# A change to a kernel

A Trainium2 kernel in raw Bass. Each change is traced through the code before it is run; then its result is given, and at the end why.

## The reference

~~~python
import numpy as np
import jax
import jax.numpy as jnp
def _softmax(x, axis=-1):
    return jax.nn.softmax(x, axis=axis)
def _gelu(x):
    return jax.nn.gelu(x, approximate=True)
def _silu(x):
    return jax.nn.silu(x)
def _sigmoid(x):
    return jax.nn.sigmoid(x)
def _layernorm(x, axis=-1, eps=1e-5):
    m = jnp.mean(x, axis=axis, keepdims=True)
    v = jnp.var(x, axis=axis, keepdims=True)
    return (x - m) / jnp.sqrt(v + eps)
def _scatter_add(tgt, idx, src, axis=0):
    return tgt.at[idx].add(src)
def _segment_sum(src, seg, n):
    return jax.ops.segment_sum(src, seg, n)
kernel_name = 'mk_adj_preln_d1_adj_256_5315cd'
def setup_inputs(seed: int = 0):
    np.random.seed(seed)
    _w = jnp.asarray
    def _rec_inputs():
        import jax
        import jax.numpy as jnp
        _gk = jax.random.key(seed)
        x = -0.0005207 + 1.001 * jax.random.normal(jax.random.fold_in(_gk, 1), (8192, 256), jnp.float32)
        _a = jax.random.bernoulli(jax.random.fold_in(_gk, 2), 0.00390625, (8192, 8192))
        adj = _a.astype(jnp.int32)
        return x, adj
    x, adj = _rec_inputs()
    def _L0_gnn_setup():
        import jax, jax.numpy as jnp
        import numpy as np
        N, F_IN, F_OUT = (8192, 256, 256)
        ALPHA = 0.2
        NEG = -9000000000000000.0
        key = jax.random.key(seed)
        k1, k2, k3, k4, k5 = jax.random.split(key, 5)
        h = jax.random.normal(k1, (N, F_IN), dtype=jnp.float32)
        adj = jax.random.randint(k2, (N, N), 0, 2, dtype=jnp.int32)
        W_w = jax.random.normal(k3, (F_IN, F_OUT), dtype=jnp.float32) / np.sqrt(F_IN)
        W_b = jax.random.normal(k4, (F_OUT,), dtype=jnp.float32) * 0.01
        a = jax.random.normal(k5, (2 * F_OUT, 1), dtype=jnp.float32) / np.sqrt(2 * F_OUT)
        return {'h': h, 'adj': adj, 'W_w': W_w, 'W_b': W_b, 'a': a}
    _L0_gnn_all = _L0_gnn_setup()
    _L0_gnn_in = {k: v for k, v in _L0_gnn_all.items() if k in ('W_w', 'W_b', 'a', )}
    del _L0_gnn_all
    return {
        "x": x,
        "adj": adj,
        "L0_gnn_W_w": _L0_gnn_in["W_w"],
        "L0_gnn_W_b": _L0_gnn_in["W_b"],
        "L0_gnn_a": _L0_gnn_in["a"],
    }
def reference(x, adj, L0_gnn_W_w, L0_gnn_W_b, L0_gnn_a):
    import jax
    import jax.numpy as jnp
    def _L0_gnn_ref(h, adj, W_w, W_b, a):
        import jax, jax.numpy as jnp
        import numpy as np
        N, F_IN, F_OUT = (8192, 256, 256)
        ALPHA = 0.2
        NEG = -9000000000000000.0
        Wh = h @ W_w + W_b
        a1 = a[:F_OUT, 0]
        a2 = a[F_OUT:, 0]
        e = jax.nn.leaky_relu((Wh @ a1)[:, None] + (Wh @ a2)[None, :], negative_slope=ALPHA)
        attention = jnp.where(adj > 0, e, NEG)
        attention = jax.nn.softmax(attention, axis=1)
        h_prime = attention @ Wh
        return h_prime
    h = jnp.maximum(_layernorm(x, axis=-1), 0.0)
    x = x + _L0_gnn_ref(h, adj, L0_gnn_W_w, L0_gnn_W_b, L0_gnn_a)
    return x
_drawn_inputs = setup_inputs
def setup_inputs(seed=0):
    import zlib
    import numpy as np
    out = dict(_drawn_inputs(seed))
    spreads = {}
    factors = {'L0_gnn_W_b': 6.633}
    for name, (base, spread) in spreads.items():
        noise = np.random.default_rng([zlib.crc32(name.encode()), seed]).standard_normal(out[name].shape)
        drawn = base * np.exp(spread * noise) if base else spread * noise
        out[name] = jnp.asarray(drawn.astype(out[name].dtype))
    for name, factor in factors.items():
        out[name] = (out[name] * factor).astype(out[name].dtype)
    return out
~~~

## The kernel

This version passes the check below. Parts that the changes do not touch are left out, as marked.

~~~python
import concourse.bass as bass
from concourse import mybir
from contextlib import ExitStack
F32 = mybir.dt.float32
F16 = mybir.dt.float16
BF16 = mybir.dt.bfloat16
I32 = mybir.dt.int32
ALU = mybir.AluOpType
ACT = mybir.ActivationFunctionType
AX = mybir.AxisListType
RMAX = bass.bass_isa.ReduceOp.max
RADD = bass.bass_isa.ReduceOp.add
P = 128
QP = 32
NQ = P // QP
SLOPE = 0.2
# ... lines 17 to 22 stand in the diff
    F2 = F + 2
    SLOT = F2
    JQ = N // NQ
    NB = JQ // QP
    G = 8
    NG = NB // G
    R = 2 * P
    NSB = N // R
    NR = N // P
    SQ = NSB // NQ
# ... lines 33 to 38 stand in the diff
    adj_v = adj.rearrange("(s q r) (a g j) -> s a g r q j", q=R // QP, r=QP, a=NQ, g=NG)
    srow = nc.dram_tensor("neg_s_rows", [NQ, SQ * R], F32)
    srow_by_block = srow.ap().rearrange("a (w i) -> (a w) i", w=SQ)
    ctx = ExitStack()
    with ctx:
        def sb(name, shape, dt):
            return ctx.enter_context(nc.sbuf_tensor(name, shape, dt))
        def sem(name):
            return ctx.enter_context(nc.semaphore(name))
        X = sb("X", [P, NB, 4 * SLOT], F16)
        Xp = X[:, :, :].rearrange("p b (k f) -> p b k f", k=4)
# ... lines 50 to 52 left out
        wh = Xw[:, :, F2:F2 + F]
        wh_one = Xw[:, :, F2:F2 + F1]
        s_in = Xw[:, :, F2 + F]
        t_in = Xw[:, :, F2 + F1]
        flat_hi_0 = sb("flat_hi_0", [P, AHEAD, F2], F16)
        def flat_hi(b, first=False):
            return flat_hi_0[:, b, 0:F1] if first else Xp[:, b - AHEAD, 3, 0:F1]
        nat = sb("adj_rows", [P, 2, R // QP, G * QP], I32)
        rows16 = sb("adj_rows16", [P, 2, 4, G * QP, 2], BF16)
        cols16 = sb("adj_cols16", [P, G, R], BF16)
        side = sb("side", [P, G, R], BF16)
        masks = sb("masks", [P, 4, 2, G, R], BF16)
        neg_s = sb("neg_s", [P, R], F32)
        neg_s_stage = sb("neg_s_stage", [P, R], F32)
        part = sb("part", [P, 2, 2, F1], F32)
        xres = sb("xres", [P, 2, F], F32)
        res = sb("res", [P, 2, F], F32)
        den = sb("den", [P, 4, 2], F32)
        sum_wh = sb("sum_wh", [P, F], F32)
        t_j = sb("t_j", [P, NB], F32)
# ... lines 73 to 81 stand in the diff
            for d in shape:
                size *= d
            v = free[:, at:at + size]
            if len(shape) == 2:
                v = v.rearrange("p (a b) -> p a b", a=shape[0])
# ... lines 87 to 115 stand in the diff
        ps_hT, ps_wh = ps[0:2], ps[2:4]
        s_par = sem("params_loaded")
        s_x = [sem(f"x_loaded{k}") for k in range(NB // XG)]
        s_nat = [sem(f"adj_loaded{k}") for k in range(2)]
        s_srow = sem("neg_s_rows_stored")
        s_stage = sem("neg_s_staged")
# ... lines 122 to 156 stand in the diff
        s_relu = sem("adj_read")
        s_cast = sem("adj_cast")
# ... lines 159 to 161 left out
        s_ns = sem("neg_s_ready")
        s_mul = sem("half_unit_multiplied")
        s_ev = [sem(f"acc{e}_evacuated") for e in range(2)]
# ... lines 165 to 169 left out
        def _(sp):
# ... lines 171 to 179 left out
            def load_adj(sblk, g):
                for q in range(NQ):
                    sp.dma_start(nat[QP * q:QP * (q + 1), g % 2, :, :], adj_v[sblk, q, g]).then_inc(s_nat[g % 2], 16)
            def stage_neg_s(sblk):
                sp.dma_start(neg_s_stage[:, :], srow_by_block[bass.ds(sblk, 1), :].broadcast_to([P, R])).then_inc(s_stage, 16)
            def load_xres(sblk):
                sp.dma_start(xres[:, :, :], x_rows[sblk]).then_inc(s_xres, 16)
            def store(sblk):
                sp.dma_start(out_rows[sblk], res[:, :, :]).then_inc(s_out, 16)
            for g in range(NG):
                if g >= 2:
# ... lines 191 to 200 stand in the diff
                for g in range(NG):
                    sp.wait_ge(s_relu, 2 * NG * s + 2 * (g - 1))
                    load_adj(s, g)
                    if g == 0:
                        sp.wait_ge(s_ns, s)
                        stage_neg_s(s)
                    if g == 5:
                        sp.wait_ge(s_res, s)
                        store(s - 1)
                sp.wait_ge(s_out, 16 * s)
                load_xres(s)
            sp.wait_ge(s_res, NSB)
            store(NSB - 1)
            sp.wait_ge(s_out, 16 * NSB)
        @block.gpsimd
        def _(pool):
            nc.gpsimd.memset(ident[:, :], 0.0).then_inc(s_ident, 1)
# ... lines 218 to 254 stand in the diff
                    act.wait_ge(s_ht, b - 1)
                nc.scalar.activation(h[:, k, :], x_in[:, b, :], ACT.Relu, scale=rstd[:, bass.ds(b, 1)],
                                     bias=shift[:, bass.ds(b, 1)]).then_inc(s_h, 1)
            def copy_hT(b, k, first):
                act.wait_ge(s_ht, b + 1)
# ... lines 260 to 287 stand in the diff
                    act.wait_ge(s_tr, n - 1)
                for e in range(2):
                    nc.scalar.activation(rows16[:, g % 2, :, :, e], nat[:, g % 2, 4 * e:4 * e + 4, :],
                                         ACT.Relu).then_inc(s_relu, 1)
# ... lines 292 to 337 stand in the diff
                    if g == 1:
                        evacuate(s - 1)
            evacuate(NSB - 1)
        @block.vector
        def _(dve):
            steps = [0]
            def step(ins):
# ... lines 345 to 350 stand in the diff
                    step(nc.vector.tensor_tensor_reduce(out=prod[:, :], in0=Wx[:, k, 0:F], in1=a_row[:, n, :],
                                                        scale=1.0, scalar=0.0, op0=ALU.mult, op1=ALU.add,
                                                        accum_out=Wx[:, k, F + n:F + n + 1]))
            for n in range(2):
# ... lines 355 to 365 stand in the diff
                cols = slice(k * XG, (k + 1) * XG)
                dve.wait_ge(s_bn, (k + 1) * XG)
                for n in range(XG):
# ... lines 369 to 376 stand in the diff
                dve.wait_ge(s_norm, k + 1)
# ... lines 378 to 449 stand in the diff
                dve.wait_ge(s_m, 2 * n)
                src = rows16[:, g % 2].rearrange("p q j e -> p q (j e)").bitcast(I32)
                nc.vector.transpose(cols16[:, :, :].rearrange("p b i -> p (b i)").bitcast(I32)
                                    .rearrange("p (b q r) -> p q b r", b=G, q=4),
                                    src.rearrange("p q (b c) -> p q b c", b=G)).then_inc(s_tr, 1)
                if not first_use:
                    dve.wait_ge(s_mul, 2 * n - 6)
                for b in range(G):
                    col = slice(g * G + b, g * G + b + 1)
                    ins = nc.vector.tensor_scalar(side[:, b, :], neg_s[:, :], t_j[:, col], p_j[:, col],
                                                  ALU.is_lt, ALU.mult)
                ins.then_inc(s_side, 1)
                dve.wait_ge(s_tr, n + 1)
                dve.wait_ge(s_side, n + 1)
# ... lines 464 to 470 stand in the diff
                dve.wait_ge(s_hi2, b + 1)
                dve.wait_ge(s_lo1, b + 1)
                nc.vector.scalar_tensor_tensor(out=Xp[:, b, 2, 0:F1], in0=wh_one[:, b, :], scalar=c_j[:, 1, bass.ds(b, 1)],
                                               in1=flat_hi(b, first), op0=ALU.mult, op1=ALU.subtract).then_inc(s_X, 1)
            def finish(sblk):
                base = EPI * sblk
                for e in range(2):
                    dve.wait_ge(s_ev[e], 2 * sblk + 4)
                total = part[:, :, 0, :]
                nc.vector.tensor_tensor(total, part[:, :, 0, :], part[:, :, 1, :], ALU.add).then_inc(s_epi, 1)
# ... lines 481 to 486 left out
                nc.vector.reciprocal(den[:, 2, :], den[:, 1, :]).then_inc(s_epi, 1)
                dve.wait_ge(s_epi, base + 4)
                nc.vector.tensor_tensor(den[:, 3, :], den[:, 0, :], den[:, 2, :], ALU.mult).then_inc(s_epi, 1)
                dve.wait_ge(s_xres, 16 * sblk + 16)
                for e in range(2):
                    ins = nc.vector.scalar_tensor_tensor(out=res[:, e, :], in0=part[:, e, 0, 0:F], scalar=den[:, 2, e:e + 1],
                                                         in1=xres[:, e, :], op0=ALU.mult, op1=ALU.add)
                ins.then_inc(s_epi, 1)
                dve.wait_ge(s_epi, base + 6)
                for e in range(2):
                    ins = nc.vector.scalar_tensor_tensor(out=res[:, e, :], in0=sum_wh[:, :], scalar=den[:, 3, e:e + 1],
# ... lines 498 to 520 stand in the diff
                    unit_masks(NG * s + g, g, False)
# ... lines 522 to 525 left out
        def _(pe):
            pe.wait_ge(s_ident, 2)
            def transpose_h(b, k, first):
                pe.wait_ge(s_h, b + 1)
                if not first:
                    pe.wait_ge(s_hT, b - 1)
                for c in range(KF):
                    ins = nc.tensor.transpose(ps_hT[k][:, c * P:(c + 1) * P], h[:, k, c * P:(c + 1) * P], ident[:, :])
                ins.then_inc(s_ht, 1)
            def project(b, k, first):
                pe.wait_ge(s_hT, b + 1)
                if not first:
                    pe.wait_ge(s_wh, b - 1)
                for c in range(KF):
# ... lines 540 to 575 stand in the diff
                for g in range(NG):
                    pe.wait_ge(s_m, 2 * (NG * s + g + 1 - NG))
                    pe.wait_ge(s_X, G * (g + 1))
                    for e in range(2):
                        if g == 0:
                            pe.wait_ge(s_ev[e], 2 * s)
                        for b in range(G):
                            for k in range(2):
                                lhsT = masks[:, g % 4, k, b, :].rearrange("p (i e) -> p e i", e=2)[:, e, :]
                                c = g * G + b
                                parts = [Xp[:, c, 0, 0:F1], Xp[:, c, 1, 0:F1]] if k == 0 else \
                                    [flat_hi(c, c < AHEAD), Xp[:, c, 2, 0:F1]]
                                for n, rhs in enumerate(parts):
                                    ins = nc.tensor.matmul(acc[e][k][:, 0:F1], lhsT, rhs, start=(c == 0 and n == 0),
# ... lines 590 to 606 left out
~~~

## The check

Each version is built for the chip and then run in the instruction-level simulator with its race detector on. The run must end, and the outputs must be finite and agree with the reference within bounds. A version can fail by a data race, a semaphore race, a deadlock, NaN or inf, wrong values, a read of memory that it has not written, or a refusal by the build. The simulator fills memory that was never written with NaN and refuses most reads of bytes that still belong to an earlier tile. The race detector takes semaphore waits and drains, with what follows from them, as order. Queue order serves between TensorE's matmuls and transposes, except in the row-tile case below; on another engine it does not order a compute instruction's write after an earlier compute instruction's read, whatever the distance. It also counts as data races, when nothing orders them, two engines on one PSUM bank and 32-partition quadrant, reads included; two matmuls from different row tiles of one tiling mode into one bank and quadrant; and two Pool instructions in which different Q7 cores both read or both write the same 16 partitions, the cores being counted from each operand's start partition. A wait on an engine's compute instruction covers its earlier compute instructions. Most reads of SBUF or PSUM bytes last written under another tensor's name are refused, padding included.

## Change 1, to the kernel above

~~~diff
--- before.py
+++ after.py
@@ -17,6 +17,15 @@
 EPS = 1e-5
 EXPONENT = 0x7F800000
 HEADROOM = 2.0 ** 11
+def walk(eng, lo, hi, cuts, body):
+    edges = [lo] + [c for c in sorted(set(cuts)) if lo < c < hi] + [hi]
+    for at, until in zip(edges, edges[1:]):
+        yield at
+        if until - at == 1:
+            body(at, at)
+        else:
+            with eng.Fori(at, until) as pair:
+                body(pair, at)
 def gat_layer(nc, x, adj, W_w, W_b, a, out):
     N, F = x.shape
     F1 = F + 1
@@ -33,6 +42,11 @@
     KF = F // P
     XG = 16
     AHEAD = 3
+    NP = NB // 2
+    NK = NB // XG
+    GP = XG // 2
+    LAG = GP + 2
+    FIRSTS = [LAG, LAG + 1, LAG + 2]
     x_cols = x.rearrange("(a b c) f -> a c b f", a=NQ, b=NB)
     x_rows = x.rearrange("(s e m) f -> s m e f", e=2, m=P)
     out_rows = out.rearrange("(s e m) f -> s m e f", e=2, m=P)
@@ -73,9 +87,14 @@
         p_j = sb("p_j", [P, NB], F32)
         c_j = sb("c_j", [P, 2, NB], F32)
         uv = sb("uv", [P, 2, NR], F32)
-        ext = sb("ext", [P, 2], F32)
-        top = sb("top", [P, 2], F32)
+        ext = sb("ext", [P, 1], F32)
+        top = sb("top", [P, 1], F32)
         sc = sb("sc", [P, 12], F32)
+        power = sb("power", [P, XG + 2], F32)
+        sq = sc[:, 2:4]
+        norm_w, norm_wa2 = sc[:, 2:3], sc[:, 3:4]
+        wh_bound, x_bound, half_scale = sc[:, 4:5], sc[:, 6:7], sc[:, 7:8]
+        reach, t_min = sc[:, 5:6], sc[:, 8:9]
         free = masks[:, :, :, :, :].rearrange("p n k b r -> p (n k b r)").bitcast(F32)
         def carve(at, *shape):
             size = 1
@@ -87,29 +106,32 @@
             if len(shape) == 3:
                 v = v.rearrange("p (a b c) -> p a b c", a=shape[0], b=shape[1])
             return v, at + size
-        w_max = 4 * 2 * G * R // 2
+        SLOTW = 2 * G * R // 2
         a_row, at = carve(0, 2, F)
         prod, at = carve(at, F)
-        h, at = carve(at, 2, F)
-        hT, at = carve(at, 2, F)
         st, at = carve(at, XG, 6)
-        guard, at = carve(at, 2, NR)
         mv, at = carve(at, XG, 2)
         rstd, at = carve(at, NB)
         shift, at = carve(at, NB)
-        wh_sum, at = carve(at, 2, F)
-        ones, at = carve(at, P)
-        srow_sb, at = carve(at, SQ * R)
-        diag, at = carve(at, SQ * R)
         Wx, at = carve(at, KF, F2)
         bias, at = carve(at, F2)
-        ident, at = carve(at, P)
-        quad, at = carve(at, NQ)
         t_c, at = carve(at, NB)
         neg_sj, at = carve(at, NB)
         two_over_p, at = carve(at, NB)
+        assert at <= SLOTW
+        h, at = carve(SLOTW, 2, F)
+        hT, at = carve(at, 2, F)
+        ident, at = carve(at, P)
+        wh_sum, at = carve(at, 2, F)
+        ones, at = carve(at, P)
+        guard, at = carve(at, 2, NR)
         s_i, at = carve(at, NR)
-        assert at <= w_max, (at, w_max)
+        quad, at = carve(at, NQ)
+        assert at <= 2 * SLOTW
+        diag, at = carve(2 * SLOTW, SQ * R)
+        wsq, _ = carve(2 * SLOTW, KF, F2)
+        srow_sb, at = carve(3 * SLOTW, SQ * R)
+        assert at <= 4 * SLOTW
         acc = [[ctx.enter_context(nc.psum_tensor(f"acc{e}{k}", [P, 512], F32)) for k in range(2)]
                for e in range(2)]
         ps = [ctx.enter_context(nc.psum_tensor(f"ps{i}", [P, 512], F32)) for i in range(4)]
@@ -122,35 +144,39 @@
         s_xres = sem("xres_loaded")
         s_out = sem("out_stored")
         s_ident = sem("ident_step")
-        s_wsq = sem("w_squares_in_partition")
-        s_wsq_all = sem("w_squares_summed")
-        s_wnorm = sem("w_norm_ready")
+        s_wsq = sem("w_squares_ready")
+        s_wsq_ps = sem("w_squares_in_psum")
+        s_wsq_f = sem("w_squares_scaled")
+        s_wnorm = sem("w_norms_ready")
+        s_bound = sem("t_bound_ready")
+        s_reach = sem("reach_ready")
+        s_wsum_ps = sem("sum_wh_in_psum")
+        s_wsum = sem("sum_wh_ready")
+        s_ns0_ps = sem("first_neg_s_in_psum")
+        s_ext = sem("extremes_ready")
+        s_top = sem("extremes_of_all_ready")
+        s_uvx = sem("row_exponents_ready")
+        s_uv = sem("row_factors_ready")
+        s_chain = sem("vector_chain")
+        s_bn = sem("bn_step")
         s_var = sem("variance_ready")
-        s_std = sem("std_ready")
+        s_rstd = sem("rstd_ready")
         s_norm = sem("norm_factors_ready")
         s_diag = sem("diag_ready")
         s_srow_ps = sem("neg_s_rows_in_psum")
         s_scol_ps = sem("neg_s_columns_in_psum")
-        s_wsum_ps = sem("sum_wh_in_psum")
         s_srow_sb = sem("neg_s_rows_ready")
         s_si = sem("s_i_ready")
-        s_wsum = sem("sum_wh_ready")
-        s_ext = sem("extremes_ready")
-        s_top = sem("extremes_of_all_ready")
-        s_dt = sem("t_centred")
+        s_dt = sem("t_shifted")
         s_exp = sem("column_exps_ready")
-        s_uvx = sem("row_exponents_ready")
-        s_uv = sem("row_factors_ready")
         s_c = sem("column_factors_ready")
-        s_chain = sem("vector_chain")
-        s_bn = sem("bn_step")
         s_h = sem("h_ready")
         s_ht = sem("h_transposed")
         s_hT = sem("hT_ready")
         s_whp = sem("wh_in_psum")
         s_wh = sem("wh_ready")
         s_sum = sem("wh_summed")
-        s_hi1 = sem("steep_hi_ready")
+        s_hi1 = [sem(f"steep_hi_ready{k}") for k in range(2)]
         s_hi2 = sem("flat_hi_ready")
         s_lo1 = sem("steep_lo_ready")
         s_X = sem("X_ready")
@@ -191,10 +217,9 @@
                     sp.wait_ge(s_relu, 2 * (g - 1))
                 load_adj(0, g)
                 if g == 1:
-                    sp.wait_ge(s_srow_sb, 1)
+                    sp.wait_ge(s_srow_sb, NK)
                     sp.dma_start(srow.ap(), srow_sb[0:NQ, :]).then_inc(s_srow, 16)
                     sp.wait_ge(s_srow, 16)
-                    stage_neg_s(0)
                 if g == 6:
                     load_xres(0)
             with sp.Fori(1, NSB) as s:
@@ -218,37 +243,41 @@
             pool.wait_ge(s_ident, 1)
             nc.gpsimd.affine_select(out=ident[:, :], in_=ident[:, :], compare_op=ALU.not_equal, fill=1.0, base=0,
                                     pattern=[[-1, P]], channel_multiplier=1).then_inc(s_ident, 1)
-            pool.wait_ge(s_wsq, 1)
-            nc.gpsimd.partition_all_reduce(sc[:, 1:2], sc[:, 0:1], P, RADD).then_inc(s_wsq_all, 1)
-            def add_wh(b, k, first):
-                pool.wait_ge(s_wh, b + 1)
-                if first:
-                    nc.gpsimd.tensor_copy(wh_sum[:, k, :], wh[:, b, :]).then_inc(s_sum, 1)
-                else:
-                    pool.wait_ge(s_sum, b - 1)
-                    nc.gpsimd.tensor_tensor(wh_sum[:, k, :], wh_sum[:, k, :], wh[:, b, :], ALU.add).then_inc(s_sum, 1)
-            for k in range(2):
-                add_wh(k, k, True)
-            with pool.Fori(1, NB // 2) as pair:
-                for k in range(2):
-                    add_wh(2 * pair + k, k, False)
-            pool.wait_ge(s_ext, 1)
-            nc.gpsimd.partition_all_reduce(top[:, :], ext[:, :], P, RMAX).then_inc(s_top, 1)
-            pool.wait_ge(s_c, 1)
-            for b in range(NB):
-                nc.gpsimd.tensor_scalar(Xp[:, b, 0, 0:F1], wh_one[:, b, :], c_j[:, 0, b:b + 1], None,
-                                        ALU.mult).then_inc(s_hi1, 1)
+            nc.gpsimd.memset(power[:, 0:XG], -0.5).then_inc(s_ident, 1)
+            nc.gpsimd.memset(power[:, XG:XG + 2], 0.5).then_inc(s_ident, 1)
+            pool.wait_ge(s_wsq_f, 1)
+            nc.gpsimd.tensor_tensor(sq, sq, power[:, XG:XG + 2], ALU.pow).then_inc(s_wnorm, 1)
+            def root(k):
+                pool.wait_ge(s_var, k + 1)
+                v = rstd[:, k * XG:(k + 1) * XG]
+                nc.gpsimd.tensor_tensor(v, v, power[:, 0:XG], ALU.pow).then_inc(s_rstd, 1)
+            root(0)
+            for pair in range(NP + LAG):
+                if pair % GP == GP // 2 and pair < NP - GP:
+                    root(pair // GP + 1)
+                if pair < NP:
+                    for k in range(2):
+                        b = 2 * pair + k
+                        pool.wait_ge(s_wh, b + 1)
+                        if pair == 0:
+                            nc.gpsimd.tensor_copy(wh_sum[:, k, :], wh[:, b, :]).then_inc(s_sum, 1)
+                        else:
+                            pool.wait_ge(s_sum, b - 1)
+                            nc.gpsimd.tensor_tensor(wh_sum[:, k, :], wh_sum[:, k, :], wh[:, b, :], ALU.add).then_inc(s_sum, 1)
+                if pair == NP + 1:
+                    pool.wait_ge(s_ext, 1)
+                    nc.gpsimd.partition_all_reduce(top[:, :], ext[:, :], P, RMAX).then_inc(s_top, 1)
+                if pair >= LAG:
+                    b = 2 * (pair - LAG) + 1
+                    pool.wait_ge(s_c, b // XG + 1)
+                    nc.gpsimd.tensor_scalar(Xp[:, b, 0, 0:F1], wh_one[:, b, :], c_j[:, 0, b:b + 1], None,
+                                            ALU.mult).then_inc(s_hi1[1], 1)
         @block.scalar
         def _(act):
-            act.wait_ge(s_par, 16 * (KF + 3))
-            nc.scalar.activation(xres[:, :, :], Wx[:, :, 0:F], ACT.Square, accum_out=sc[:, 0:1]).then_inc(s_wsq, 1)
-            act.wait_ge(s_wsq_all, 1)
-            nc.scalar.activation(sc[:, 2:3], sc[:, 1:2], ACT.Sqrt, scale=float(F)).then_inc(s_wnorm, 1)
-            def std(k):
-                act.wait_ge(s_var, k + 1)
-                v = rstd[:, k * XG:(k + 1) * XG]
-                nc.scalar.activation(v, v, ACT.Sqrt).then_inc(s_std, 1)
-            std(0)
+            act.wait_ge(s_chain, 1 + 2 * KF)
+            nc.scalar.activation(wsq, Wx, ACT.Square).then_inc(s_wsq, 1)
+            act.wait_ge(s_wnorm, 1)
+            nc.scalar.activation(reach, norm_wa2, ACT.Exp, scale=2.0 * SLOPE).then_inc(s_reach, 1)
             act.wait_ge(s_norm, 1)
             def normalise(b, k, first):
                 if not first:
@@ -260,28 +289,33 @@
                 if not first:
                     act.wait_ge(s_whp, b - 1)
                 nc.scalar.copy(hT[:, k, :], ps_hT[k][:, 0:F]).then_inc(s_hT, 1)
-            normalise(0, 0, True)
-            normalise(1, 1, True)
-            copy_hT(0, 0, True)
-            normalise(2, 0, False)
-            copy_hT(1, 1, True)
-            def pairs(lo, hi):
-                with act.Fori(lo, hi) as pair:
-                    for k in range(2):
-                        normalise(2 * pair + k + 1, (k + 1) % 2, False)
-                        copy_hT(2 * pair + k, k, False)
-            at_pair = 1
-            for k in range(1, NB // XG):
-                turn = k * XG // 2
-                pairs(at_pair, turn - 2)
-                std(k)
-                pairs(turn - 2, turn - 1)
-                act.wait_ge(s_norm, k + 1)
-                at_pair = turn - 1
-            pairs(at_pair, NB // 2 - 1)
-            normalise(NB - 1, 1, False)
-            copy_hT(NB - 2, 0, False)
-            copy_hT(NB - 1, 1, False)
+            def exps(k):
+                act.wait_ge(s_dt, k + 1)
+                cols = slice(k * XG, (k + 1) * XG)
+                nc.scalar.activation(c_j[:, 0, cols], t_c[:, cols], ACT.Exp)
+                nc.scalar.activation(c_j[:, 1, cols], t_c[:, cols], ACT.Exp, scale=SLOPE)
+                nc.scalar.activation(p_j[:, cols], t_c[:, cols], ACT.Exp, scale=1.0 - SLOPE).then_inc(s_exp, 1)
+            def copy_s(k):
+                act.wait_ge(s_srow_ps, k + 1)
+                nc.scalar.copy(srow_sb[0:NQ, 512 * k:512 * (k + 1)], acc[1][0][0:NQ, :]).then_inc(s_srow_sb, 1)
+                if k == 0:
+                    act.wait_ge(s_ns0_ps, 1)
+                    nc.scalar.copy(neg_s[:, :], acc[1][1][:, 0:R]).then_inc(s_ns, 1)
+                if k == NK - 1:
+                    act.wait_ge(s_scol_ps, NK)
+                    s_cols = acc[0][0][:, 0:NR].rearrange("p (w e a) -> p a w e", e=2, a=NQ)
+                    for q in range(NQ):
+                        nc.scalar.mul(s_i[:, q * 2 * SQ:(q + 1) * 2 * SQ].rearrange("p (w e) -> p w e", e=2),
+                                      s_cols[:, q, :, :], -1.0).then_inc(s_si, 1)
+            def high_parts(q, at):
+                nc.scalar.mul(Xp[:, 2 * q, 0, 0:F1], wh_one[:, 2 * q, :],
+                              c_j[:, 0, bass.ds(2 * q, 1)]).then_inc(s_hi1[0], 1)
+                for k in range(2):
+                    b = 2 * q + k
+                    first = 2 * at + k < AHEAD
+                    if not first:
+                        act.wait_ge(s_X, b - AHEAD + 1)
+                    nc.scalar.mul(flat_hi(b, first), wh_one[:, b, :], c_j[:, 1, bass.ds(b, 1)]).then_inc(s_hi2, 1)
             def cast(n, g, first):
                 act.wait_ge(s_nat[g % 2], NQ * 8 * n + NQ * 8 * (2 - g % 2))
                 if not first:
@@ -292,46 +326,47 @@
                 act.wait_ge(s_relu, 2 * n + 2)
                 flat = rows16[:, g % 2].rearrange("p q j e -> p (q j e)")
                 nc.scalar.sign(flat, flat).then_inc(s_cast, 1)
-            act.wait_ge(s_srow_ps, 1)
-            for k in range(4):
-                ins = nc.scalar.copy(srow_sb[0:NQ, 512 * k:512 * (k + 1)], ps[k][0:NQ, :])
-            ins.then_inc(s_srow_sb, 1)
-            act.wait_ge(s_scol_ps, 1)
-            s_cols = acc[0][0][:, 0:NR].rearrange("p (w e a) -> p a w e", e=2, a=NQ)
-            for q in range(NQ):
-                ins = nc.scalar.mul(s_i[:, q * 2 * SQ:(q + 1) * 2 * SQ].rearrange("p (w e) -> p w e", e=2),
-                                    s_cols[:, q, :, :], -1.0)
-            ins.then_inc(s_si, 1)
-            act.wait_ge(s_wsum_ps, 1)
-            nc.scalar.copy(sum_wh[:, :], acc[0][1][:, 0:F]).then_inc(s_wsum, 1)
-            act.wait_ge(s_dt, 1)
-            nc.scalar.activation(c_j[:, 0, :], t_c[:, :], ACT.Exp)
-            nc.scalar.activation(c_j[:, 1, :], t_c[:, :], ACT.Exp, scale=SLOPE)
-            nc.scalar.activation(p_j[:, :], t_c[:, :], ACT.Exp, scale=1.0 - SLOPE)
-            nc.scalar.activation(sc[:, 6:7], sc[:, 5:6], ACT.Exp, scale=SLOPE).then_inc(s_exp, 1)
-            act.wait_ge(s_uvx, 1)
-            nc.scalar.activation(uv[:, :, :], uv[:, :, :], ACT.Exp).then_inc(s_uv, 1)
-            for g in range(2):
-                cast(g, g, True)
-            act.wait_ge(s_c, 1)
-            def high_part(b, first):
-                if not first:
-                    act.wait_ge(s_X, b - AHEAD + 1)
-                nc.scalar.mul(flat_hi(b, first), wh_one[:, b, :], c_j[:, 1, bass.ds(b, 1)]).then_inc(s_hi2, 1)
+            def turn(pair, at):
+                if at < NP:
+                    for k in range(2):
+                        if at + k < NP:
+                            normalise(2 * pair + k + 1, (k + 1) % 2, at == 0 and k == 0)
+                        copy_hT(2 * pair + k, k, at == 0)
+                if at >= LAG:
+                    high_parts(pair - LAG, at - LAG)
+            normalise(0, 0, True)
+            cuts = [1, NP - 1, NP, LAG + 4, NP + 4, NP + 7] + FIRSTS
+            for k in range(NK):
+                cuts += [k * GP - 1, (k + 1) * GP + 1, (k + 1) * GP + 2, (k + 1) * GP + 3]
+            for at in walk(act, 0, NP + LAG, cuts, turn):
+                k, due = at // GP, at % GP
+                if due == GP - 1 and k + 1 < NK:
+                    act.wait_ge(s_norm, k + 2)
+                if due == 1 and 1 <= k:
+                    exps(k - 1)
+                if due == 2 and 1 <= k:
+                    act.wait_ge(s_c, k)
+                if due == 3 and 1 <= k:
+                    copy_s(k - 1)
+                if at == LAG + 4:
+                    cast(0, 0, True)
+                    cast(1, 1, True)
+                if at == NP + 4:
+                    act.wait_ge(s_wsum_ps, 1)
+                    nc.scalar.copy(sum_wh[:, :], acc[0][1][:, 0:F]).then_inc(s_wsum, 1)
+                    act.wait_ge(s_uvx, 1)
+                    nc.scalar.activation(uv[:, :, :], uv[:, :, :], ACT.Exp).then_inc(s_uv, 1)
+                    cast(2, 2, False)
+                if at == NP + 7:
+                    cast(3, 3, False)
             def evacuate(sblk):
                 for e in range(2):
                     act.wait_ge(s_mul, 2 * NG * sblk + 2 * NG - 1 + e)
                     for k in range(2):
                         nc.scalar.mul(part[:, e, k, :], acc[e][k][:, 0:F1],
                                       uv[:, k, bass.ds(2 * sblk + e, 1)]).then_inc(s_ev[e], 1)
-            for g in range(NG):
-                if g == 0:
-                    for b in range(AHEAD + 1):
-                        high_part(b, b < AHEAD)
-                with act.Fori(g * G if g else AHEAD + 1, (g + 1) * G) as b:
-                    high_part(b, False)
-                if g + 2 < NG:
-                    cast(g + 2, g + 2, False)
+            for g in range(4, NG):
+                cast(g, g, False)
             with act.Fori(1, NSB) as s:
                 for g in range(NG):
                     cast(NG * s + g, g, False)
@@ -345,6 +380,7 @@
                 steps[0] += 1
                 ins.then_inc(s_chain, 1)
                 dve.wait_ge(s_chain, steps[0])
+            step(nc.vector.memset(ones, 1.0))
             dve.wait_ge(s_par, 16 * (KF + 3))
             for k in range(KF):
                 for n in range(2):
@@ -355,11 +391,18 @@
                 step(nc.vector.tensor_tensor_reduce(out=prod[:, :], in0=bias[:, 0:F], in1=a_row[:, n, :],
                                                     scale=1.0, scalar=0.0, op0=ALU.mult, op1=ALU.add,
                                                     accum_out=bias[:, F + n:F + n + 1]))
-            step(nc.vector.memset(ones[:, :], 1.0))
-            step(nc.vector.tensor_reduce(sc[:, 3:4], bias[:, 0:F], AX.X, ALU.max, apply_absolute_value=True))
+            step(nc.vector.tensor_reduce(wh_bound, bias[:, 0:F], AX.X, ALU.max, apply_absolute_value=True))
             step(nc.vector.memset(quad[:, :], 0.0))
             for q in range(NQ):
                 step(nc.vector.memset(quad[QP * q:QP * (q + 1), q:q + 1], 1.0))
+            dve.wait_ge(s_ident, 2)
+            for q in range(NQ):
+                step(nc.vector.tensor_copy(prod[QP * q:QP * (q + 1), 0:QP],
+                                           ident[QP * q:QP * (q + 1), QP * q:QP * (q + 1)]))
+            dve.wait_ge(s_wsq_ps, 1)
+            step(nc.vector.tensor_reduce(sq[:, 0:1], ps_wh[1][:, 0:F], AX.X, ALU.max))
+            step(nc.vector.tensor_copy(sq[:, 1:2], ps_wh[1][:, F + 1:F2]))
+            nc.vector.tensor_scalar(sq, sq, float(F), None, ALU.mult).then_inc(s_wsq_f, 1)
             def stats(b, n):
                 nc.vector.bn_stats(st[:, n, :], x_in[:, b, :]).then_inc(s_bn, 1)
             def norm(k):
@@ -369,8 +412,7 @@
                     ins = nc.vector.bn_aggr(mv[:, n, :], st[:, n, :])
                 step(ins)
                 nc.vector.tensor_scalar(rstd[:, cols], mv[:, :, 1], EPS, None, ALU.add).then_inc(s_var, 1)
-                dve.wait_ge(s_std, k + 1)
-                step(nc.vector.reciprocal(rstd[:, cols], rstd[:, cols]))
+                dve.wait_ge(s_rstd, k + 1)
                 ins = nc.vector.scalar_tensor_tensor(out=shift[:, cols], in0=mv[:, :, 0], scalar=-1.0, in1=rstd[:, cols],
                                                      op0=ALU.mult, op1=ALU.mult)
                 ins.then_inc(s_norm, 1)
@@ -378,72 +420,42 @@
             def add_bias(b, k):
                 dve.wait_ge(s_whp, b + 1)
                 nc.vector.tensor_tensor(wh_s_t[:, b, :], ps_wh[k][:, 0:F2], bias[:, :], ALU.add).then_inc(s_wh, 1)
-            dve.wait_ge(s_x[0], 16 * NQ)
-            for n in range(XG):
-                stats(n, n)
-            norm(0)
-            for k in range(NB // XG):
-                first, half, last = k * XG // 2, (2 * k + 1) * XG // 4, (k + 1) * XG // 2
-                more = k + 1 < NB // XG
-                if more:
-                    dve.wait_ge(s_x[k + 1], 16 * NQ)
-                for pair in range(first, half):
-                    for n in range(2):
-                        add_bias(2 * pair + n, n)
-                    if more:
-                        for n in range(4 * (pair - first), 4 * (pair - first) + 4):
-                            stats((k + 1) * XG + n, n)
-                if more:
-                    norm(k + 1)
-                with dve.Fori(half, last) as pair:
-                    for n in range(2):
-                        add_bias(2 * pair + n, n)
-            dve.wait_ge(s_wh, NB)
-            step(nc.vector.tensor_scalar(neg_sj[:, :], s_in, -1.0, None, ALU.mult))
-            step(nc.vector.tensor_copy(t_j[:, :], t_in))
-            dve.wait_ge(s_ident, 2)
-            for q in range(NQ):
-                step(nc.vector.tensor_copy(prod[QP * q:QP * (q + 1), 0:QP],
-                                           ident[QP * q:QP * (q + 1), QP * q:QP * (q + 1)]))
             dg = diag.rearrange("p (w q r e) -> p w q r e", w=SQ, q=4, e=2)
-            ns = neg_sj[:, :].rearrange("p (w e q) -> p w q e", w=SQ, e=2)
-            for w in range(SQ):
-                ins = nc.vector.tensor_tensor(dg[:, w], prod[:, 0:QP].unsqueeze(1).unsqueeze(3).broadcast_to([P, 4, QP, 2]),
-                                              ns[:, w].unsqueeze(2).broadcast_to([P, 4, QP, 2]), ALU.mult)
-            ins.then_inc(s_diag, 1)
-            nc.vector.tensor_reduce(ext[:, 0:1], t_j[:, :], AX.X, ALU.max)
-            step(nc.vector.tensor_reduce(sc[:, 4:5], t_j[:, :], AX.X, ALU.min))
-            nc.vector.tensor_scalar(ext[:, 1:2], sc[:, 4:5], -1.0, None, ALU.mult).then_inc(s_ext, 1)
-            step(nc.vector.memset(s_in, 1.0))
-            dve.wait_ge(s_wnorm, 1)
-            step(nc.vector.tensor_scalar(sc[:, 3:4], sc[:, 3:4], sc[:, 2:3], 1.0, ALU.add, ALU.max))
-            dve.wait_ge(s_top, 1)
-            step(nc.vector.tensor_scalar(sc[:, 9:10], top[:, 1:2], -1.0, None, ALU.mult))
-            step(nc.vector.tensor_scalar(sc[:, 5:6], top[:, 0:1], top[:, 1:2], None, ALU.add))
-            nc.vector.tensor_scalar(t_c[:, :], t_j[:, :], sc[:, 9:10], None, ALU.subtract).then_inc(s_dt, 1)
-            dve.wait_ge(s_si, 1)
-            step(nc.vector.tensor_scalar(guard[:, 0, :], s_i[:, :], top[:, 0:1], None, ALU.add))
-            step(nc.vector.scalar_tensor_tensor(out=guard[:, 1, :], in0=guard[:, 0, :], scalar=SLOPE, in1=guard[:, 0, :],
-                                                op0=ALU.mult, op1=ALU.max))
-            step(nc.vector.tensor_scalar(s_i[:, :], s_i[:, :], sc[:, 9:10], None, ALU.add))
-            step(nc.vector.scalar_tensor_tensor(out=uv[:, 0, :], in0=s_i[:, :], scalar=1.0, in1=guard[:, 1, :],
-                                                op0=ALU.mult, op1=ALU.subtract))
-            nc.vector.scalar_tensor_tensor(out=uv[:, 1, :], in0=s_i[:, :], scalar=SLOPE, in1=guard[:, 1, :],
-                                           op0=ALU.mult, op1=ALU.subtract).then_inc(s_uvx, 1)
-            dve.wait_ge(s_exp, 1)
-            step(nc.vector.tensor_scalar(p_j[:, :], p_j[:, :], 1.0, None, ALU.max))
-            step(nc.vector.tensor_scalar(p_j[:, :].bitcast(I32), p_j[:, :].bitcast(I32), EXPONENT, None, ALU.bitwise_and))
-            step(nc.vector.tensor_scalar(two_over_p[:, :].bitcast(I32), p_j[:, :].bitcast(I32), EXPONENT, None, ALU.bitwise_xor))
-            step(nc.vector.tensor_scalar(sc[:, 7:8], sc[:, 6:7], sc[:, 3:4], None, ALU.mult))
-            step(nc.vector.tensor_scalar(sc[:, 8:9].bitcast(I32), sc[:, 7:8].bitcast(I32), EXPONENT, EXPONENT,
-                                         ALU.bitwise_and, ALU.bitwise_xor))
-            step(nc.vector.tensor_scalar(sc[:, 8:9], sc[:, 8:9], HEADROOM, None, ALU.mult))
-            step(nc.vector.tensor_scalar(c_j[:, 1, :], c_j[:, 1, :], sc[:, 8:9], 2.0, ALU.mult, ALU.mult))
-            nc.vector.scalar_tensor_tensor(out=c_j[:, 0, :], in0=c_j[:, 0, :], scalar=sc[:, 8:9],
-                                           in1=two_over_p[:, :], op0=ALU.mult, op1=ALU.mult).then_inc(s_c, 1)
-            dve.wait_ge(s_uv, 1)
-            dve.wait_ge(s_wsum, 1)
-            dve.wait_ge(s_srow, 16)
+            ns = neg_sj.rearrange("p (w e q) -> p w q e", w=SQ, e=2)
+            def shift_t(k):
+                cols = slice(k * XG, (k + 1) * XG)
+                dve.wait_ge(s_wh, (k + 1) * XG)
+                step(nc.vector.tensor_copy(t_j[:, cols], t_in[:, cols]))
+                nc.vector.tensor_scalar(t_c[:, cols], t_j[:, cols], t_min, None, ALU.subtract).then_inc(s_dt, 1)
+                step(nc.vector.tensor_scalar(neg_sj[:, cols], s_in[:, cols], -1.0, None, ALU.mult))
+                step(nc.vector.memset(s_in[:, cols], 1.0))
+                for w in range(k * SQ // NK, (k + 1) * SQ // NK):
+                    ins = nc.vector.tensor_tensor(dg[:, w], prod[:, 0:QP].unsqueeze(1).unsqueeze(3).broadcast_to([P, 4, QP, 2]),
+                                                  ns[:, w].unsqueeze(2).broadcast_to([P, 4, QP, 2]), ALU.mult)
+                ins.then_inc(s_diag, 1)
+            def column_factors(k):
+                cols = slice(k * XG, (k + 1) * XG)
+                p, ip = p_j[:, cols], two_over_p[:, cols]
+                dve.wait_ge(s_exp, k + 1)
+                step(nc.vector.tensor_scalar(p, p, 1.0, None, ALU.max))
+                step(nc.vector.tensor_scalar(p.bitcast(I32), p.bitcast(I32), EXPONENT, None, ALU.bitwise_and))
+                step(nc.vector.tensor_scalar(ip.bitcast(I32), p.bitcast(I32), EXPONENT, None, ALU.bitwise_xor))
+                step(nc.vector.tensor_scalar(c_j[:, 1, cols], c_j[:, 1, cols], half_scale, 2.0, ALU.mult, ALU.mult))
+                nc.vector.scalar_tensor_tensor(out=c_j[:, 0, cols], in0=c_j[:, 0, cols], scalar=half_scale,
+                                               in1=ip, op0=ALU.mult, op1=ALU.mult).then_inc(s_c, 1)
+            def row_exponents():
+                dve.wait_ge(s_top, 1)
+                dve.wait_ge(s_si, NQ)
+                step(nc.vector.tensor_scalar(guard[:, 0, :], s_i, top[:, 0:1], None, ALU.add))
+                step(nc.vector.scalar_tensor_tensor(out=guard[:, 1, :], in0=guard[:, 0, :], scalar=SLOPE,
+                                                    in1=guard[:, 0, :], op0=ALU.mult, op1=ALU.max))
+                step(nc.vector.tensor_scalar(s_i, s_i, t_min, None, ALU.add))
+                step(nc.vector.scalar_tensor_tensor(out=uv[:, 0, :], in0=s_i, scalar=1.0, in1=guard[:, 1, :],
+                                                    op0=ALU.mult, op1=ALU.subtract))
+                ins = nc.vector.scalar_tensor_tensor(out=uv[:, 1, :], in0=s_i, scalar=SLOPE, in1=guard[:, 1, :],
+                                                     op0=ALU.mult, op1=ALU.subtract)
+                ins.then_inc(s_uvx, 1)
+                dve.wait_ge(s_uvx, 1)
             def unit_masks(n, g, first_use):
                 slot = g % 4
                 dve.wait_ge(s_cast, n + 1)
@@ -464,7 +476,6 @@
                 nc.vector.tensor_tensor(masks[:, slot, 0], side[:, :, :], cols16[:, :, :], ALU.mult).then_inc(s_m, 1)
                 nc.vector.tensor_tensor(masks[:, slot, 1], cols16[:, :, :], side[:, :, :], ALU.is_gt).then_inc(s_m, 1)
             def steep_low(b):
-                dve.wait_ge(s_hi1, b + 1)
                 nc.vector.scalar_tensor_tensor(out=Xp[:, b, 1, 0:F1], in0=wh_one[:, b, :], scalar=c_j[:, 0, bass.ds(b, 1)],
                                                in1=Xp[:, b, 0, 0:F1], op0=ALU.mult, op1=ALU.subtract).then_inc(s_lo1, 1)
             def flat_low(b, first):
@@ -498,23 +509,66 @@
                                                          in1=res[:, e, :], op0=ALU.mult, op1=ALU.add)
                     ins.then_inc(s_epi if e == 0 else s_res, 1)
             def spread_neg_s(sblk):
-                dve.wait_ge(s_stage, 16 * sblk + 16)
+                dve.wait_ge(s_stage, 16 * sblk)
                 nc.vector.tensor_copy(neg_s[:, :], neg_s_stage[:, :]).then_inc(s_ns, 1)
                 dve.wait_ge(s_ns, sblk + 1)
-            spread_neg_s(0)
-            for g in range(NG):
-                unit_masks(g, g, g < 4)
-                if g == 0:
-                    for b in range(0, AHEAD + 1, 2):
-                        for k in range(2):
-                            steep_low(b + k)
-                        for k in range(2):
-                            flat_low(b + k, b + k < AHEAD)
-                with dve.Fori(g * G // 2 if g else (AHEAD + 1) // 2, (g + 1) * G // 2) as pair:
-                    for k in range(2):
-                        steep_low(2 * pair + k)
-                    for k in range(2):
-                        flat_low(2 * pair + k, False)
+            def turn(pair, at):
+                k = at // GP
+                if at < NP:
+                    for n in range(2):
+                        add_bias(2 * pair + n, n)
+                if at % GP < GP // 2 and k + 1 < NK:
+                    for n in range(4):
+                        stats(4 * pair - k * XG + XG + n, 4 * pair - 2 * k * XG + n)
+                if at >= LAG:
+                    q = pair - LAG
+                    for n in range(2):
+                        dve.wait_ge(s_hi1[n], q + 1)
+                        steep_low(2 * q + n)
+                    for n in range(2):
+                        flat_low(2 * q + n, 2 * (at - LAG) + n < AHEAD)
+            dve.wait_ge(s_x[0], 16 * NQ)
+            for n in range(XG):
+                stats(n, n)
+            norm(0)
+            dve.wait_ge(s_wnorm, 1)
+            step(nc.vector.tensor_scalar(wh_bound, wh_bound, norm_w, 1.0, ALU.add, ALU.max))
+            step(nc.vector.tensor_scalar(t_min, bias[:, F + 1:F2], norm_wa2, None, ALU.subtract))
+            dve.wait_ge(s_reach, 1)
+            step(nc.vector.tensor_scalar(x_bound, reach, wh_bound, None, ALU.mult))
+            step(nc.vector.tensor_scalar(half_scale.bitcast(I32), x_bound.bitcast(I32), EXPONENT, EXPONENT,
+                                         ALU.bitwise_and, ALU.bitwise_xor))
+            step(nc.vector.tensor_scalar(half_scale, half_scale, HEADROOM, None, ALU.mult))
+            cuts = [NP, NP + 4, NP + 7] + FIRSTS
+            for k in range(NK):
+                cuts += [k * GP, k * GP + GP // 2, (k + 1) * GP, (k + 1) * GP + 2]
+            for at in walk(dve, 0, NP + LAG, cuts, turn):
+                k, due = at // GP, at % GP
+                if due == GP // 2 and k + 1 < NK:
+                    norm(k + 1)
+                if due == 0 and k >= 1:
+                    shift_t(k - 1)
+                if due == 0 and k + 1 < NK:
+                    dve.wait_ge(s_x[k + 1], 16 * NQ)
+                if due == 2 and k >= 1:
+                    column_factors(k - 1)
+                if at == NP:
+                    nc.vector.tensor_reduce(ext[:, 0:1], t_j[:, :], AX.X, ALU.max).then_inc(s_ext, 1)
+                if at == NP + 2:
+                    dve.wait_ge(s_diag, NK)
+                    dve.wait_ge(s_c, NK)
+                    dve.wait_ge(s_ns, 1)
+                    unit_masks(0, 0, True)
+                if at == NP + 4:
+                    row_exponents()
+                    dve.wait_ge(s_wsum_ps, 1)
+                    unit_masks(1, 1, True)
+                if at == NP + 7:
+                    unit_masks(2, 2, True)
+            dve.wait_ge(s_srow, 16)
+            unit_masks(3, 3, True)
+            for g in range(4, NG):
+                unit_masks(g, g, False)
             with dve.Fori(1, NSB) as s:
                 spread_neg_s(s)
                 for g in range(NG):
@@ -540,36 +594,44 @@
                     ins = nc.tensor.matmul(ps_wh[k][:, 0:F2], hT[:, k, c * P:(c + 1) * P], Wx[:, c, :],
                                            start=(c == 0), stop=(c == KF - 1))
                 ins.then_inc(s_whp, 1)
+            dg = diag.rearrange("p (w i e) -> p w e i", w=SQ, e=2)
+            def spread_s(k):
+                pe.wait_ge(s_diag, k + 1)
+                if k >= 1:
+                    pe.wait_ge(s_srow_sb, k)
+                nc.tensor.matmul(acc[1][0][0:NQ, :], quad, diag[:, 512 * k:512 * (k + 1)],
+                                 start=True, stop=True).then_inc(s_srow_ps, 1)
+                if k == 0:
+                    nc.tensor.matmul(acc[1][1][:, 0:R], ones[0:QP, :], diag[0:QP, 0:R],
+                                     start=True, stop=True).then_inc(s_ns0_ps, 1)
+                for w in range(k * SQ // NK, (k + 1) * SQ // NK):
+                    for e in range(2):
+                        at = (2 * w + e) * NQ
+                        ins = nc.tensor.matmul(acc[0][0][:, at:at + NQ], dg[:, w, e, :], quad, start=True, stop=True)
+                ins.then_inc(s_scol_ps, 1)
+            def turn(pair, at):
+                for k in range(2):
+                    if at + k < NP:
+                        transpose_h(2 * pair + k + 1, (k + 1) % 2, at == 0 and k == 0)
+                    project(2 * pair + k, k, at == 0)
+            pe.wait_ge(s_wsq, 1)
+            for c in range(KF):
+                ins = nc.tensor.matmul(ps_wh[1][:, 0:F2], ones, wsq[:, c, :], start=(c == 0), stop=(c == KF - 1))
+            ins.then_inc(s_wsq_ps, 1)
+            pe.wait_ge(s_wnorm, 1)
             transpose_h(0, 0, True)
-            transpose_h(1, 1, True)
-            project(0, 0, True)
-            transpose_h(2, 0, False)
-            project(1, 1, True)
-            with pe.Fori(1, NB // 2 - 1) as pair:
-                for k in range(2):
-                    transpose_h(2 * pair + k + 1, (k + 1) % 2, False)
-                    project(2 * pair + k, k, False)
-            transpose_h(NB - 1, 1, False)
-            project(NB - 2, 0, False)
-            project(NB - 1, 1, False)
-            pe.wait_ge(s_diag, 1)
-            pe.wait_ge(s_hT, NB)
-            pe.wait_ge(s_wh, NB)
-            for k in range(4):
-                ins = nc.tensor.matmul(ps[k][0:NQ, :], quad[:, :], diag[:, 512 * k:512 * (k + 1)], start=True, stop=True)
-            ins.then_inc(s_srow_ps, 1)
-            dg = diag.rearrange("p (w i e) -> p w e i", w=SQ, e=2)
-            for w in range(SQ):
-                for e in range(2):
-                    at = (2 * w + e) * NQ
-                    ins = nc.tensor.matmul(acc[0][0][:, at:at + NQ], dg[:, w, e, :], quad[:, :], start=True, stop=True)
-            ins.then_inc(s_scol_ps, 1)
+            cuts = [1, NP - 1] + [(k + 1) * GP + 1 for k in range(NK)]
+            for at in walk(pe, 0, NP, cuts, turn):
+                if at % GP == 1 and at > GP:
+                    spread_s(at // GP - 1)
+            spread_s(NK - 1)
             pe.wait_ge(s_sum, NB)
             for k in range(2):
                 ins = nc.tensor.matmul(acc[0][1][:, 0:F], ones[:, :], wh_sum[:, k, :], start=(k == 0), stop=(k == 1))
             ins.then_inc(s_wsum_ps, 1)
-            pe.wait_ge(s_si, 1)
+            pe.wait_ge(s_si, NQ)
             pe.wait_ge(s_wsum, 1)
+            pe.wait_ge(s_srow_sb, NK)
             for e in range(2):
                 pe.sem_inc(s_ev[e], 2)
             with pe.Fori(1, NSB + 1) as s:
~~~

### Trace

1. The diff hunk by hunk.
 - `walk` and constants: N=8192, F=256 give NB=64, NP=32, NK=4, GP=8, LAG=10, FIRSTS=[10,11,12], SQ=8, R=256.
 - `sc` gets named columns 2 to 8, `power` [P,18] is new, and `ext`/`top` shrink to one column.
 - `free` is carved again over the four mask slots, with `wsq` over `diag`.
 - Semaphores are renamed or added, and `s_hi1` becomes a pair.
 - SP drops `stage_neg_s(0)`.
 - Pool gets two `power` memsets, `pow` roots, and the odd high parts.
 - ACT and DVE get one walked pipeline; masks 0 to 2 are built inside it.
 - PE gets the column-norm matmuls and `spread_s`.

2. Carve sizes in fp32 words, with SLOTW=2048. Slot 0: 512+256+96+32+64+64+516+258+64+64+64 = 1990. Slot 1: 512+512+128+512+128+128+64+4 = 1988. `diag` and `srow_sb` fill 2048 each. All the asserts hold. `wsq` lies under `diag`, but DVE has `dve.wait_ge(s_wsq_ps, 1)` long before `shift_t(0)` writes `diag`, so PE has finished reading.

3. Do the cuts reach every event? ACT yields at 7, 15, 23 (`s_norm` 2, 3, 4), at 9, 17, 25, 33 (`exps`), at 10, 18, 26, 34 (`s_c`), and at 11, 19, 27, 35 (`copy_s`). Pair 31 stands alone: k=0 normalises 63, k=1 is skipped. For DVE at pair 4 the `stats` arguments give b=32+n, slot 16+n only if k were 0; but `at % GP < GP // 2` is false there. Pair 3 gives b=28+n, slot 12+n. Pair 8 (k=1) gives b=32+n, slot n. Indices are right.

4. Deadlock at the turns? DVE `norm(1)` at 4 needs Pool `root(1)` at pair 4; Pool's earlier pairs need `s_wh` 8, supplied by DVE pairs 0 to 3. DVE turn 10 does `add_bias(20)`, `add_bias(21)` before waiting for `s_hi1`, and Pool pair 10 needs exactly `s_wh` 22. PE at 9 needs `s_diag` 1, made by DVE at 8 from `s_wh` 16. ACT at 11 needs `s_srow_ps` 1 from PE at 9. No cycle here.

5. The tail. SP waits `s_srow_sb` 4 (ACT at 35) before loading adjacency group 2. ACT at 36 needs `s_wsum_ps` and `s_uvx`; DVE at 36 does `row_exponents` after `s_si` 4 from ACT at 35, and `s_top` from Pool at 33. `cast(2)` needs `s_tr` 1 from DVE at 34, whose `cast(0)` ran at ACT 14. `cast(3)` at 39 needs `s_tr` 2 from DVE at 36. The order closes.

6. Mask slots over live parameters. Slot 0 at 34: `s_diag` 4 covers `neg_sj` and `prod`, `s_c` 4 covers `two_over_p` and, through `s_exp`, ACT's `t_c`; `Wx` and `shift` are covered through `s_whp` 64. Slot 1 at 36: `s_wsum_ps` covers `hT`, `ident`, `ones`, `wh_sum`, `quad`; `dve.wait_ge(s_uvx, 1)` covers `guard` and `s_i`. Slot 2 follows the same PE wait, slot 3 follows `s_srow` 16.

7. X over wh. `flat_low(2q)` follows both `s_hi1` waits; Pool's `s_hi1[1]` at pair q+10 also covers its earlier sum of those columns. `flat_hi(b)` waits `s_X` b-2, thus `flat_low(b-3)`, which itself waited for `s_hi2`. First uses at pairs 10 and 11 select `flat_hi_0` for b=0, 1, 2. Closed.

8. Removed waits: `s_uv` and `s_wsum` on DVE. `uv` is read by ACT's `evacuate`; between them ACT's `cast(2)` waits its own later `s_relu`, which covers the `uv` exponent. `sum_wh` is read in `finish` after `s_ev`, a later ACT increment. `stage_neg_s(0)` is gone, and `dve.wait_ge(s_stage, 16 * sblk)` fits one stage per later block; ACT supplies `s_ns` 1.

9. PSUM. `acc[1][0]` is reused only after `pe.wait_ge(s_srow_sb, k)`. The 32-row matmul with `ones[0:QP, :]` writes `acc[1][1]`; ACT reads it in `copy_s(0)`, and PE's `s_srow_sb` 4 precedes the main matmuls. `ps_wh[1]` is read by DVE before `s_wsq_f`, and PE waits `s_wnorm` before reuse.

10. Values. The bound is sqrt(F) times the norm of W a2, about 11, so t - `t_min` lies within 0 to about 23. `x_bound` times the scale stays below 2^15 in fp16, with the factor of 2 from truncating p. The shift cancels in `uv`, which adds `t_min`.

11. The new tensor `power`. Writers: `nc.gpsimd.memset(power[:, 0:XG], -0.5).then_inc(s_ident, 1)` and the 0.5 memset, bringing `s_ident` to 3 and 4. First reader: `nc.gpsimd.tensor_tensor(sq, sq, power[:, XG:XG + 2], ALU.pow)`. Which wait stands between? Only `pool.wait_ge(s_wsq_f, 1)`.

12. Does `s_wsq_f` follow the memsets? DVE's chain holds `dve.wait_ge(s_ident, 2)`, which covers only the ident memset and `affine_select`. `s_wsq_ps` comes from PE, which waits `s_ident` 2 and `s_wsq`; ACT's square waits `s_chain` 5. Nothing waits `s_ident` 3 or 4. The same holds for `root(0)`: `s_var` 1 comes from DVE's `norm(0)`, which precedes `dve.wait_ge(s_wnorm, 1)`.

13. Does Pool's queue close it? The partitions match core for core, so the cross-core staleness the Trainium skill describes for GPSIMD does not arise. But it also says completion gates only what waits on the instruction's semaphore and does not hold back the next Pool instruction. The check counts waits and drains as order and grants queue order to TensorE; the same stream puts `pool.wait_ge(s_ident, 1)` between the ident memset and its read. The read of `power` is thus a write-then-read pair with no wait, on every schedule. Whether a same-core pair is let through is the remaining doubt.

14. Weighing: slots, banks, pipeline waits and numbers close. The one open place is `power`, written by Pool memsets whose increments nobody awaits and read by the next Pool instruction. The forecast is a data race on `power`, met at the first `pow`; passing is possible if same-core Pool order is accepted.

Verdict before the run: it fails with a data race (chance of passing: 42 in 100).

### Result

The version failed with a data race.

~~~text
RaceCondition: Single-core race (core 0)
READ(power) without proper synchronization with prior op WRITE(power) which is Pool instruction #9, but this READ is only synchronized with Pool instructions through #7.
Prior Instruction I-337 :  PL Memset out=[dt.float32@power_set+16:[[18, 128], [1, 2]]] mode=Const constant=1056964608  update:S[ident_step]++1
Current Instruction I-339 :  PL TensorTensor wait:S[w_squares_scaled]>=1 out=[dt.float32@sc_set+2:[[12, 128], [1, 2]]] in=[dt.float32@sc_set+2:[[12, 128], [1, 2]], dt.float32@power_set+16:[[18, 128], [1, 2]]] op=AluOpType.pow  update:S[w_norms_ready]++1
~~~

## Trying a fix

Steps 11 and 12 found this fault. Pool #9, I-337, is the 0.5 memset of `power`; I-339 is the first `pow`, holding only `s_wsq_f`, named `w_squares_scaled`. Its order reaches Pool #7. One wait for `s_ident` 4 there also serves `root(0)` and later roots.

~~~diff
--- before.py
+++ after.py
@@ -246,4 +246,5 @@
             nc.gpsimd.memset(power[:, 0:XG], -0.5).then_inc(s_ident, 1)
             nc.gpsimd.memset(power[:, XG:XG + 2], 0.5).then_inc(s_ident, 1)
+            pool.wait_ge(s_ident, 4)
             pool.wait_ge(s_wsq_f, 1)
             nc.gpsimd.tensor_tensor(sq, sq, power[:, XG:XG + 2], ALU.pow).then_inc(s_wnorm, 1)
~~~

Four Pool instructions each raise `s_ident` by 1, so the count of 4 is reached without another engine and covers both memsets of `power`. The waits for 2 on PE and DVE stay satisfied. No deadlock or space cost arises. What remains is a second fault in the long walked pipeline, which this early race could have hidden, such as an overlap of `X`, a mask slot or a numerical bound; steps 6 to 10 found none. Chance of passing: 77 in 100.

The patched version passed the check.

The run confirms that one wait for `s_ident` 4 is enough for the check; the patched version was not run on a chip. The patch cures the fault and keeps the whole change. It gives up only the freedom of a `pow` to start before the two memsets of `power` complete. The wait could also stand after `pool.wait_ge(s_wsq_f, 1)`, as long as it precedes the first `pow`.

## Why change 1 failed

The deciding rule is the check's, as the message applies it: on Pool, queue order alone does not order a read after an earlier write, even on the same engine. Before the change there was no `power`: the square roots were ACT activations with `ACT.Sqrt`, and Pool's one such early pair, the `ident` memset and `affine_select`, had `pool.wait_ge(s_ident, 1)` between them.

On a chip: both operands start at partition 0 and span 128 partitions, so each core reads what it wrote itself. The Trainium skill's GPSIMD page says core k starts the next instruction after finishing its own share, and describes stale reads only across cores; it does not plainly promise same-core visibility. Harm is unclear; not run.

The trace in hindsight. The forecast was right. Steps 11 to 13 decided it, and they hold. Step 4's "needs exactly `s_wh` 22" stands: Pool pair 10 adds blocks 20 and 21, so it does need 22. Step 2's 1990 and 1988, step 3's yields and step 5's waits also recount correctly. Step 3's "only if k were 0" is wrongly put: at pair 4 `k = at // GP` is 0, so only the false `at % GP < GP // 2` keeps `stats` from slot 16.

Step 13's doubt, whether a same-core Pool pair is let through, is settled for the checker: it is not. Step 10's "about 11" rests on an estimate of the drawn weights. The passing run of the patched version shows no second fault in slots, pipeline or values.

To carry over. When a change adds data that Pool, or another engine whose queue order the check does not count, both writes and reads, look for a drain or a wait on the increment of the writing instruction or of a later compute instruction on that engine. A wait on another engine serves too if it follows from such a wait, so trace it back to the exact semaphore count it implies.
